# A change to a kernel

A Trainium2 kernel in raw Bass. Each change is traced through the code before it is run; then its result is given, and at the end why.

## The inputs

From the reference program:

~~~python
kernel_name = 'mk_xattn_ffn_d1_seqx_r4_c6fb13'
~~~

The reference program's inputs, by name, type and shape:

~~~text
x: float32 [4, 512, 256]
ctx_1024: float32 [4, 1024, 256]
L0_xattn_Wq: float32 [256, 256]
L0_xattn_bq: float32 [256]
L0_xattn_Wo: float32 [256, 256]
L0_xattn_bo: float32 [256]
L0_ffn_wg1: float32 [256, 64]
L0_ffn_bg1: float32 [64]
L0_ffn_wg2: float32 [64, 40]
L0_ffn_bg2: float32 [40]
L0_ffn_We: float32 [20, 256, 256]
L0_ffn_be: float32 [20, 256]
~~~

## The kernel

This version passes the check below. Parts that the changes do not touch are left out, as marked.

~~~python
from contextlib import ExitStack
import concourse.bass as bass
from concourse import mybir
ALU = mybir.AluOpType
ACT = mybir.ActivationFunctionType
AX_X = mybir.AxisListType.X
F32 = mybir.dt.float32
F32R = mybir.dt.float32r
U32 = mybir.dt.uint32
P = 128
B, L, S, D = 4, 512, 1024, 256
H = 16
E = D // H
KC = D // P
NX = 20
HID = D // 4
GH = 4
NG = H // GH
LT = L // P
ST = S // P
NT = B * LT
SCALE = float(E) ** -0.5
EPS = 1e-5
VW = E + 1
PAIRS = NX // 2
PER_GROUP = GH * S // (2 * KC * 2 * D)
LOADS = 8
RAW = 3
Q_SLABS = (0, 0, 1)
K_SLABS = (0, 1, 0)
MROW = 3 * E
HI, LO = 0, 1
TERMS = [(a, w, k) for a, w in ((HI, HI), (LO, HI), (HI, LO)) for k in range(KC)]
def wait(eng, sem, value):
    if not isinstance(value, int) or value > 0:
        eng.wait_ge(sem, value)
def mixed_kernel(nc, x, ctx_in, wq, bq, wo, bo, wg1, bg1, wg2, bg2, we, be, out):
    q_parts = nc.dram_tensor("q_parts", [B, 2, NG, GH, E, L], F32, kind="Internal").ap()
    k_parts = nc.dram_tensor("k_parts", [B, 2, NG, GH, E, S], F32, kind="Internal").ap()
    attn_rows = nc.dram_tensor("attn_rows", [B, L, D], F32, kind="Internal").ap()
    v_parts = nc.dram_tensor("v_parts", [B, NG, P, ST, GH * VW], F32, kind="Internal").ap()
    with ExitStack() as whole:
        def kept(name, shape, dt):
            return whole.enter_context(nc.sbuf_tensor(name, shape, dt))
        psum = whole.enter_context(nc.psum_tensor("psum", [P, 8, 512], F32))
        ident = kept("ident", [P, P], F32)
        wo_t = kept("wo_t", [P, 2, KC, D], F32R)
        wg1_t = kept("wg1_t", [P, 2, KC, P], F32R)
        w_t = kept("w_t", [P, PAIRS, 2, KC, 2 * D], F32R)
        k_stack = w_t[:, 0:NG * PER_GROUP].rearrange("p n a k d -> p (n a k d)").rearrange(
            "p (g j s) -> p g j s", g=NG, j=GH)
        v_stack = w_t[:, NG * PER_GROUP:PAIRS].rearrange("p n a k d -> p (n a k d)")[
            :, 0:NG * ST * GH * VW].bitcast(F32).rearrange("p (g t v) -> p g t v", g=NG, t=ST)
        q_stack = kept("q_stack", [P, NG, GH, L], F32R)
        zero_rows = kept("zero_rows", [2, L], F32)
        stack_loaded = [whole.enter_context(nc.semaphore(f"stack_loaded{g}")) for g in range(NG)]
        def load_stack(sp, b, g):
            for r, part in enumerate(Q_SLABS):
                sp.dma_start(q_stack[r * E:(r + 1) * E, g, :, :].bitcast(F32),
                             q_parts[b, part, g].rearrange("j e l -> e j l")).then_inc(stack_loaded[g], 16)
            for r, part in enumerate(K_SLABS):
                sp.dma_start(k_stack[r * E:(r + 1) * E, g, :, :].bitcast(F32),
                             k_parts[b, part, g].rearrange("j e s -> e j s")).then_inc(stack_loaded[g], 16)
            sp.dma_start(q_stack[MROW:MROW + 2, g, :, :].bitcast(F32),
                         zero_rows[:].unsqueeze(1).to_broadcast([2, GH, L])).then_inc(stack_loaded[g], 16)
            sp.dma_start(v_stack[:, g, :, :], v_parts[b, g]).then_inc(stack_loaded[g], 16)
        project(nc, psum, ident, wo_t, wg1_t, q_stack, k_stack, zero_rows, load_stack,
                x, ctx_in, wq, bq, wo, wg1, q_parts, k_parts, v_parts)
        attend_and_feed(nc, psum, ident, wo_t, wg1_t, w_t, q_stack, k_stack, v_stack, stack_loaded, load_stack,
                        attn_rows, x, bo, bg1, wg2, bg2, we, be, out)
def load_pair(sp, we, w_raw, raw_loaded, p):
    for i in range(2):
        sp.dma_start(w_raw[:, p % RAW, :, i, :], we[2 * p + i].rearrange("(k p) o -> p k o", p=P)).then_inc(
            raw_loaded[p % RAW], 16)
def project(nc, psum, ident, wo_t, wg1_t, q_stack, k_stack, zero_rows, load_stack,
            x, ctx_in, wq, bq, wo, wg1, q_parts, k_parts, v_parts):
    TILES = LT
    CH = S // L
    CHUNKS = CH + 1
    NTR = CHUNKS * KC
    TURNED = (0, 6, 0)
    PROJ, VALS = 2, (4, 6)
    with ExitStack() as ctx:
        def sb(name, shape, dt):
            return ctx.enter_context(nc.sbuf_tensor(name, shape, dt))
        def sem(name):
            return ctx.enter_context(nc.semaphore(name))
        w_nat = sb("w_nat", [P, 2, KC, D], F32)
        g_nat = sb("g_nat", [P, KC, P], F32)
        wq_t = sb("wq_t", [P, 2, KC, D], F32R)
        bq_col = sb("bq_col", [P, KC], F32)
        x_in = sb("x_in", [P, TILES, D], F32)
        c_in = [sb(f"c_in{i}", [P, TILES, D], F32) for i in range(CH)]
        stats = sb("stats", [P, TILES, 6], F32)
        mean_gap = sb("mean_gap", [P, TILES], F32)
        squares = sb("squares", [P, TILES], F32)
        gap_square = sb("gap_square", [P, TILES], F32)
        mean = sb("mean", [P, TILES], F32)
        var = sb("var", [P, TILES], F32)
        var_eps = sb("var_eps", [P, TILES], F32)
        minus_half = sb("minus_half", [P, TILES], F32)
        rstd = sb("rstd", [P, TILES], F32)
        one_row = sb("one_row", [2, P], F32)
        tok_t = [sb(f"tok_t{n}", [P, 2, KC, L], F32R) for n in range(CHUNKS)]
        k_full = [[sb(f"k_full{i}{c}", [P, L], F32) for c in range(KC)] for i in range(CH)]
        stage = [[sb(f"stage{n}{c}", [P, 2, L], F32R) for c in range(KC)] for n in range(CHUNKS)]
        v_stage = [sb(f"v_stage{i}", [P, NG, TILES, GH * VW], F32) for i in range(CH)]
        wq_loaded = sem("wq_loaded")
        consts_loaded = sem("consts_loaded")
        g_zeroed = sem("g_zeroed")
        g_loaded = sem("g_loaded")
        ident_zeroed = sem("ident_zeroed")
        ident_ready = sem("ident_ready")
        filled = sem("filled")
        cleared = sem("cleared")
        ones_set = sem("ones_set")
        wt_done = sem("wt_done")
        wt_hi = sem("wt_hi")
        wt_lo = sem("wt_lo")
        x_loaded = sem("x_loaded")
        c_loaded = [sem(f"c_loaded{i}") for i in range(CH)]
        stats_done = sem("stats_done")
        gap_done = sem("gap_done")
        squares_done = sem("squares_done")
        mean_ready = sem("mean_ready")
        square_done = sem("square_done")
        var_done = sem("var_done")
        eps_added = sem("eps_added")
        rstd_ready = sem("rstd_ready")
        norm_ready = sem("norm_ready")
        tok_done = sem("tok_done")
        tok_hi = sem("tok_hi")
        tok_lo = sem("tok_lo")
        proj_done = sem("proj_done")
        k_ready = sem("k_ready")
        proj_hi = sem("proj_hi")
        proj_lo = sem("proj_lo")
        stored = [[sem(f"stored{n}{c}") for c in range(KC)] for n in range(CHUNKS)]
        v_done = sem("v_done")
        v_ready = sem("v_ready")
        v_stored = [sem(f"v_stored{i}") for i in range(CH)]
        block = ctx.enter_context(nc.Block())
        @block.sync
        def _(sp):
            sp.dma_start(w_nat[:, 0], wq.rearrange("(c p) i -> p c i", p=P)).then_inc(wq_loaded, 16)
            sp.dma_start(bq_col[:], bq.rearrange("(c p) -> p c", p=P),
                         allow_slow_non_contiguous=True).then_inc(consts_loaded, 16)
            sp.dma_start(w_nat[:, 1], wo.rearrange("(c p) i -> p c i", p=P)).then_inc(consts_loaded, 16)
            sp.wait_ge(g_zeroed, 1)
            sp.dma_start(g_nat[:, :, 0:HID], wg1.rearrange("(k p) h -> p k h", p=P)).then_inc(g_loaded, 16)
            def store_parts(b, n):
                for c in range(KC):
                    sp.wait_ge(proj_lo, NTR * b + KC * n + c + 1)
                    for part in range(2):
                        src = stage[n][c][:, part, :].bitcast(F32)
                        rows = slice(c * P, (c + 1) * P)
                        if n == CH:
                            dst = q_parts[b, part].rearrange("g j e l -> (g j e) l")[rows, :]
                        else:
                            dst = k_parts[b, part].rearrange("g j e l -> (g j e) l")[rows, n * L:(n + 1) * L]
                        sp.dma_start(dst, src).then_inc(stored[n][c], 16)
            def store_values(b, i):
                sp.wait_ge(v_ready, 2 * TILES * b + TILES * (i + 1))
                dst = v_parts[b, :, :, i * TILES:(i + 1) * TILES, :].rearrange("g p t v -> p g t v")
                sp.dma_start(dst, v_stage[i][:]).then_inc(v_stored[i], 16)
            def batch(b):
                for i in range(CH):
                    store_parts(b, i)
                    store_values(b, i)
                store_parts(b, CH)
            def all_stored(batches):
                for n in range(CHUNKS):
                    for c in range(KC):
                        sp.wait_ge(stored[n][c], 2 * 16 * batches)
                for i in range(CH):
                    sp.wait_ge(v_stored[i], 16 * batches)
            batch(0)
            sp.wait_ge(cleared, 4)
            sp.dma_start(k_stack[MROW:MROW + 2].rearrange("p g j s -> p (g j s)").rearrange(
                "p (n l) -> p n l", l=P).bitcast(F32), one_row[:].unsqueeze(1).to_broadcast([2, NG * GH * S // P, P])
            ).then_inc(ones_set, 16)
            all_stored(1)
            load_stack(sp, 0, 0)
            with sp.Fori(1, B - 1) as b:
                batch(b)
            batch(B - 1)
            sp.wait_ge(ones_set, 16)
            all_stored(B)
        @block.gpsimd
        def _(pool):
            nc.gpsimd.memset(ident[:], 0.0).then_inc(ident_zeroed, 1)
            nc.gpsimd.memset(g_nat[:], 0.0).then_inc(g_zeroed, 1)
            pool.wait_ge(ident_zeroed, 1)
            nc.gpsimd.affine_select(out=ident[:], in_=ident[:], compare_op=ALU.not_equal, fill=1.0, base=0,
                                    pattern=[[-1, P]], channel_multiplier=1).then_inc(ident_ready, 1)
            nc.gpsimd.memset(minus_half[:], -0.5).then_inc(filled, 1)
            for i in range(CH):
                nc.gpsimd.memset(v_stage[i][:], 1.0).then_inc(filled, 1)
            pool.wait_ge(filled, 1)
            def batch(b):
                pool.wait_ge(eps_added, b + 1)
                nc.gpsimd.tensor_tensor(rstd[:], var_eps[:], minus_half[:], ALU.pow).then_inc(rstd_ready, 1)
            nc.gpsimd.memset(zero_rows[:], 0.0).then_inc(cleared, 1)
            nc.gpsimd.memset(one_row[:], 1.0).then_inc(cleared, 1)
            nc.gpsimd.memset(q_stack[:].bitcast(F32), 0.0).then_inc(cleared, 1)
            batch(0)
            nc.gpsimd.memset(k_stack[:].bitcast(F32), 0.0).then_inc(cleared, 1)
            with pool.Fori(1, B) as b:
                batch(b)
        @block.vector
        def _(dve):
            def split_weights(n, dst):
                dve.wait_ge(wt_hi, n + 1)
                src = psum[:, 2 + n, :].rearrange("p (k o) -> p k o", k=KC)
                nc.vector.tensor_tensor(dst[:, LO], src, dst[:, HI].bitcast(F32), ALU.subtract).then_inc(wt_lo, 1)
            def split_tok(b, n):
                for k in range(KC):
                    dve.wait_ge(tok_hi, NTR * b + KC * n + k + 1)
                    nc.vector.tensor_tensor(tok_t[n][:, LO, k, :], psum[:, TURNED[n] + k, :],
                                            tok_t[n][:, HI, k, :].bitcast(F32), ALU.subtract).then_inc(tok_lo, 1)
            def split_proj(b, n):
                for c in range(KC):
                    dve.wait_ge(proj_hi, NTR * b + KC * n + c + 1)
                    if n < CH:
                        nc.vector.tensor_tensor(stage[n][c][:, LO, :], k_full[n][c][:],
                                                stage[n][c][:, HI, :].bitcast(F32), ALU.subtract).then_inc(proj_lo, 1)
                    else:
                        nc.vector.scalar_tensor_tensor(
                            out=stage[n][c][:, LO, :], in0=psum[:, PROJ + c, :], scalar=bq_col[:, c:c + 1],
                            in1=stage[n][c][:, HI, :].bitcast(F32), op0=ALU.add, op1=ALU.subtract).then_inc(proj_lo, 1)
            def take_values(b, i):
                wait(dve, v_stored[i], 16 * b)
                for t in range(TILES):
                    dve.wait_ge(v_done, 2 * CH * b + 2 * i + t // 2 + 1)
                    dst = v_stage[i][:, :, t, :].rearrange("p g (j v) -> p g j v", j=GH)[:, :, :, 0:E]
                    src = psum[:, VALS[i] + t // 2, (t % 2) * D:(t % 2 + 1) * D]
                    nc.vector.tensor_copy(dst, src.rearrange("p (g j e) -> p g j e", g=NG, j=GH)).then_inc(v_ready, 1)
            def layer_norm(b):
                dve.wait_ge(x_loaded, 16 * (b + 1))
                for t in range(TILES):
                    nc.vector.bn_stats(stats[:, t, :], x_in[:, t, :]).then_inc(stats_done, 1)
                dve.wait_ge(stats_done, TILES * (b + 1))
                nc.vector.tensor_tensor(mean_gap[:], stats[:, :, 1], stats[:, :, 4], ALU.subtract).then_inc(gap_done, 1)
                nc.vector.tensor_tensor(squares[:], stats[:, :, 2], stats[:, :, 5], ALU.add).then_inc(squares_done, 1)
                dve.wait_ge(gap_done, b + 1)
                nc.vector.scalar_tensor_tensor(out=mean[:], in0=mean_gap[:], scalar=-0.5, in1=stats[:, :, 1],
                                               op0=ALU.mult, op1=ALU.add).then_inc(mean_ready, 1)
                nc.vector.scalar_tensor_tensor(out=gap_square[:], in0=mean_gap[:], scalar=0.25, in1=mean_gap[:],
                                               op0=ALU.mult, op1=ALU.mult).then_inc(square_done, 1)
                dve.wait_ge(squares_done, b + 1)
                dve.wait_ge(square_done, b + 1)
                nc.vector.scalar_tensor_tensor(out=var[:], in0=squares[:], scalar=1.0 / D, in1=gap_square[:],
                                               op0=ALU.mult, op1=ALU.add).then_inc(var_done, 1)
# ... lines 254 to 260 left out
            def batch(b, first):
                split_tok(b, 0)
                if not first:
                    split_proj(b - 1, 2)
                split_tok(b, 1)
                layer_norm(b)
                split_proj(b, 0)
                split_proj(b, 1)
                split_tok(b, 2)
                take_values(b, 0)
                take_values(b, 1)
            split_weights(0, wq_t)
            dve.wait_ge(consts_loaded, 32)
            dve.wait_ge(filled, CHUNKS)
            batch(0, True)
            with dve.Fori(1, B) as b:
                batch(b, False)
            split_proj(B - 1, 2)
            split_weights(1, wo_t)
            dve.wait_ge(wt_hi, 3)
            nc.vector.tensor_tensor(wg1_t[:, LO], g_nat[:], wg1_t[:, HI].bitcast(F32),
                                    ALU.subtract).then_inc(wt_lo, 1)
        @block.scalar
        def _(act):
            def load_tokens(b, n):
                src = x[b] if n == CH else ctx_in[b, n * L:(n + 1) * L, :]
                dst, done = (x_in, x_loaded) if n == CH else (c_in[n], c_loaded[n])
                act.dma_start(dst[:], src.rearrange("(t p) d -> p t d", p=P)).then_inc(done, 16)
            def round_weights(n, dst):
                act.wait_ge(wt_done, n + 1)
                src = psum[:, 2 + n, :].rearrange("p (k o) -> p k o", k=KC)
                nc.scalar.activation(dst[:, HI], src, ACT.Copy).then_inc(wt_hi, 1)
            def round_tok(b, n, last):
                for k in range(KC):
                    act.wait_ge(tok_done, NTR * b + KC * n + k + 1)
                    nc.scalar.activation(tok_t[n][:, HI, k, :], psum[:, TURNED[n] + k, :], ACT.Copy).then_inc(tok_hi, 1)
                if not last:
                    load_tokens(b + 1, n)
            def round_proj(b, n):
                for c in range(KC):
                    act.wait_ge(proj_done, NTR * b + KC * n + c + 1)
                    if n < CH:
                        wait(act, v_done, 2 * (CH * (b - 1) + n + 1))
                        wait(act, proj_lo, NTR * (b - 1) + KC * n + c + 1)
                        nc.scalar.activation(k_full[n][c][:], psum[:, PROJ + c, :], ACT.Identity,
                                             bias=bq_col[:, c:c + 1]).then_inc(k_ready, 1)
                for c in range(KC):
                    wait(act, stored[n][c], 2 * 16 * b)
                    if n < CH:
                        act.wait_ge(k_ready, KC * (CH * b + n) + c + 1)
                        nc.scalar.activation(stage[n][c][:, HI, :], k_full[n][c][:], ACT.Copy).then_inc(proj_hi, 1)
                    else:
                        nc.scalar.activation(stage[n][c][:, HI, :], psum[:, PROJ + c, :], ACT.Identity,
                                             bias=bq_col[:, c:c + 1]).then_inc(proj_hi, 1)
            def batch(b, first, last):
                round_tok(b, 0, last)
                if not first:
                    round_proj(b - 1, 2)
                round_tok(b, 1, last)
                round_proj(b, 0)
                round_proj(b, 1)
                round_tok(b, 2, last)
            for n in range(CHUNKS):
                load_tokens(0, n)
            round_weights(0, wq_t)
            act.wait_ge(consts_loaded, 32)
            batch(0, True, False)
            with act.Fori(1, B - 1) as b:
                batch(b, False, False)
            batch(B - 1, False, True)
            round_proj(B - 1, 2)
            round_weights(1, wo_t)
            act.wait_ge(g_loaded, 16)
            nc.scalar.activation(wg1_t[:, HI], g_nat[:], ACT.Copy).then_inc(wt_hi, 1)
        @block.tensor
        def _(pe):
            def turn_weights(n):
                for k in range(KC):
                    for c in range(KC):
                        last = nc.tensor.transpose(psum[:, 2 + n, k * D + c * P:k * D + (c + 1) * P],
                                                   w_nat[:, n, c, k * P:(k + 1) * P], ident[:])
                last.then_inc(wt_done, 1)
            def turn_tokens(b, n):
                if n == CH:
                    pe.wait_ge(norm_ready, TILES * (b + 1))
                    src = x_in
                    pe.wait_ge(tok_lo, NTR * b + KC)
                else:
                    pe.wait_ge(c_loaded[n], 16 * (b + 1))
                    src = c_in[n]
                    wait(pe, tok_lo, NTR * b)
                    if n == 1:
                        wait(pe, v_ready, TILES * CH * b)
                for k in range(KC):
                    for t in range(TILES):
                        last = nc.tensor.transpose(psum[:, TURNED[n] + k, t * P:(t + 1) * P],
                                                   src[:, t, k * P:(k + 1) * P], ident[:])
                    last.then_inc(tok_done, 1)
            def projections(b, n):
                pe.wait_ge(tok_lo, NTR * b + KC * (n + 1))
                for c in range(KC):
                    if n == 0:
                        wait(pe, proj_lo, NTR * b - KC + c + 1)
                    else:
                        pe.wait_ge(k_ready, KC * (CH * b + n - 1) + c + 1)
                    for m, (a, w, k) in enumerate(TERMS):
                        last = nc.tensor.matmul(psum[:, PROJ + c, :], wq_t[:, w, k, c * P:(c + 1) * P],
                                                tok_t[n][:, a, k, :], start=(m == 0), stop=(m == len(TERMS) - 1))
                    last.then_inc(proj_done, 1)
            def values(b, i):
                pe.wait_ge(k_ready, KC * (CH * b + i + 1))
                for pr in range(2):
                    wait(pe, v_ready, TILES * (CH * (b - 1) + i) + 2 * (pr + 1))
                    for t in (2 * pr, 2 * pr + 1):
                        for c in range(KC):
                            at = (t % 2) * D + c * P
                            last = nc.tensor.transpose(psum[:, VALS[i] + pr, at:at + P],
                                                       k_full[i][c][:, t * P:(t + 1) * P], ident[:])
                    last.then_inc(v_done, 1)
            def batch(b, first):
                turn_tokens(b, 0)
                if not first:
                    projections(b - 1, 2)
                turn_tokens(b, 1)
                projections(b, 0)
                projections(b, 1)
                turn_tokens(b, 2)
                values(b, 0)
                values(b, 1)
            pe.wait_ge(ident_ready, 1)
            pe.wait_ge(wq_loaded, 16)
            turn_weights(0)
            pe.wait_ge(wt_lo, 1)
            batch(0, True)
            with pe.Fori(1, B) as b:
                batch(b, False)
            projections(B - 1, 2)
            pe.wait_ge(consts_loaded, 32)
            pe.wait_ge(proj_lo, NTR * B)
            turn_weights(1)
def attend_and_feed(nc, psum, ident, wo_t, wg1_t, w_t, q_stack, k_stack, v_stack, stack_loaded, load_stack,
                    attn_rows, x, bo, bg1, wg2, bg2, we, be, out):
    ITEMS = LT * GH * 2
    PB = 2
    LAG = 1
    TOP = 8
    EXPERT, TURNED, LOGITS = 0, 4, 5
    SUMS, FIRST_SUMS = (6, 7), (6, 5)
    PER = 2 * LT
    with ExitStack() as ctx:
        def sb(name, shape, dt):
            return ctx.enter_context(nc.sbuf_tensor(name, shape, dt))
        def sem(name):
            return ctx.enter_context(nc.semaphore(name))
        probs = sb("probs", [P, PB, GH, L], F32)
        max_part = sb("max_part", [P, 2, GH, LT, 2], F32)
        neg_max = sb("neg_max", [P, GH, LT], F32)
        max_split = sb("max_split", [P, 2, GH, LT], F32R)
        max_rows = sb("max_rows", [2 * GH * LT, P], F32)
        o_raw = sb("o_raw", [P, L], F32)
        recip = sb("recip", [P, LT, GH], F32)
        attn_out = sb("attn_out", [P, 2, GH, LT, E], F32)
        w_raw = sb("w_raw", [P, RAW, KC, 2, D], F32)
        total = sb("total", [P, NT, D], F32)
        attn = [q_stack[:, 1, 2 * i:2 * i + 2].rearrange("p j l -> p (j l)").bitcast(F32).rearrange(
            "p (t d) -> p t d", t=LT) for i in range(2)]
        x_again = sb("x_again", [P, LT, D], F32)
        x_bias = sb("x_bias", [P, LT, D], F32)
        attn_t = sb("attn_t", [P, 2, KC, L], F32R)
        x2_norm = sb("x2_norm", [P, LT, D], F32)
        x2_t = [sb("x2_t", [P, 2, KC, L], F32R), q_stack[:, 0].rearrange("p (a k) l -> p a k l", a=2)]
        hidden = sb("hidden", [HID, L], F32)
        bo_row = sb("bo_row", [P, D], F32)
        bg1_col = sb("bg1_col", [HID, 1], F32)
        wg2_sb = sb("wg2_sb", [HID, NX], F32)
        bg2_row = sb("bg2_row", [P, NX], F32)
        be_sb = sb("be_sb", [NX, D], F32)
        stats2 = sb("stats2", [P, LT, 6], F32)
        moments2 = sb("moments2", [P, LT, 2], F32)
        var2 = sb("var2", [P, LT], F32)
        minus_half2 = sb("minus_half2", [P, LT], F32)
        rstd2 = sb("rstd2", [P, LT], F32)
        iota_x = sb("iota_x", [P, NX], F32)
        logits = sb("logits", [P, LT, NX], F32)
        shifted = sb("shifted", [P, LT, NX], F32)
        neg_top = sb("neg_top", [P, LT], F32)
        exps = sb("exps", [P, LT, NX], F32)
        exp_sum = sb("exp_sum", [P, LT], F32)
        sum_inv = sb("sum_inv", [P, LT], F32)
        route_probs = sb("route_probs", [P, LT, NX], F32)
        top = sb("top", [P, LT, TOP], F32)
        top_at = sb("top_at", [P, LT, TOP], U32)
        top_at_f = sb("top_at_f", [P, LT, 2], F32)
        picked = sb("picked", [P, 2, LT, NX], F32)
        gates = sb("gates", [P, 2, LT, NX], F32)
        gates_t = o_raw[0:NX]
        scores_done = sem("scores_done")
        scores_read = sem("scores_read")
        max_ready = sem("max_ready")
        hi_ready = sem("hi_ready")
        split_ready = sem("split_ready")
        max_turned = sem("max_turned")
        max_copied = sem("max_copied")
        max_placed = sem("max_placed")
        keyed_done = sem("keyed_done")
        exp_done = sem("exp_done")
        out_done = sem("out_done")
        out_copied = sem("out_copied")
        out_turned = sem("out_turned")
        recip_ready = sem("recip_ready")
        out_ready = sem("out_ready")
        attn_stored = [sem(f"attn_stored{i}") for i in range(2)]
        raw_loaded = [sem(f"raw_loaded{i}") for i in range(RAW)]
        small_loaded = sem("small_loaded")
        bo_loaded = sem("bo_loaded")
        consts_ready = sem("consts_ready")
        x_loaded = sem("x2_loaded")
        attn_loaded = [sem(f"attn_loaded{i}") for i in range(2)]
        bias_added = sem("bias_added")
        w_hi = sem("w_hi")
        w_lo = sem("w_lo")
        at_done = sem("at_done")
        at_hi = sem("at_hi")
        at_lo = sem("at_lo")
        proj_done = sem("oproj_done")
        total_ready = sem("total_ready")
        stats_done = sem("stats2_done")
        moments_done = sem("moments2_done")
        eps_added = sem("eps2_added")
        rstd_ready = sem("rstd2_ready")
        norm_ready = sem("norm2_ready")
        x2_done = sem("x2_done")
        x2_hi = sem("x2_hi")
        x2_lo = sem("x2_lo")
        hidden_done = sem("hidden_done")
        hidden_ready = sem("hidden_ready")
        logits_done = sem("logits_done")
        logits_ready = sem("logits_ready")
        neg_top_ready = sem("neg_top_ready")
        shifted_ready = sem("shifted_ready")
        exps_ready = sem("exps_ready")
        sum_ready = sem("sum_ready")
        inv_ready = sem("inv_ready")
        probs_ready = sem("probs_ready")
        top_ready = sem("top_ready")
        at_ready = sem("at_ready")
        at_f_ready = sem("at_f_ready")
        picked_ready = sem("picked_ready")
        gates_ready = sem("gates_ready")
        gates_turned = sem("gates_turned")
        gates_copied = sem("gates_copied")
        bias_done = sem("bias_done")
        bias_in = sem("bias_in")
        expert_done = sem("expert_done")
        expert_in = sem("expert_in")
        out_stored = sem("out_stored")
        KEYED, MAXB, OUTB = 0, 4, 7
        TURN_OUT, TURN_MAX = LAG, 5
        EXTRAS = (0, TURN_OUT, TURN_MAX, ST - 1)
        FIRST = ITEMS * 3 // 2
        def slot(st, i):
            return MAXB + (4 * st + i + sum(e < st for e in EXTRAS)) % 3
        TURN_ATTENTION, PROJECT_OUT, TURN_NORM, HIDE = (2, 5), (2, 7), (3, 4), (3, 6)
        ROUNDED = ((1, 3), (1, 4), (2, 3))
        SMALL = 4
        def pairs(eng, one, first, last):
            if last - first == 1:
                one(first)
            else:
                with eng.Fori(first, last) as p:
                    one(p)
        block = ctx.enter_context(nc.Block())
        @block.gpsimd
        def _(pool):
            pool.dma_start(bo_row[:], bo.partition_broadcast(P)).then_inc(bo_loaded, 16)
            nc.gpsimd.memset(minus_half2[:], -0.5).then_inc(consts_ready, 1)
            nc.gpsimd.iota(iota_x[:], pattern=[[1, NX]], base=0, channel_multiplier=0,
                           allow_small_or_imprecise_dtypes=True).then_inc(consts_ready, 1)
            pool.wait_ge(consts_ready, 1)
            pool.wait_ge(bo_loaded, 16)
            def add_bias(c):
                pool.wait_ge(x_loaded, 16 * (c + 1))
                wait(pool, total_ready, 2 * c)
                nc.gpsimd.tensor_tensor(x_bias[:], x_again[:],
                                        bo_row[:].unsqueeze(1).to_broadcast([P, LT, D]), ALU.add).then_inc(bias_added, 1)
            def split_weights(p):
                pool.wait_ge(w_hi, p + 1)
                nc.gpsimd.tensor_tensor(w_t[:, p, LO], w_raw[:, p % RAW].rearrange("p k i o -> p k (i o)"),
                                        w_t[:, p, HI].bitcast(F32), ALU.subtract).then_inc(w_lo, 1)
            def invert(c):
                pool.wait_ge(eps_added, c + 1)
                nc.gpsimd.tensor_tensor(rstd2[:], var2[:], minus_half2[:], ALU.pow).then_inc(rstd_ready, 1)
            split_weights(0)
            split_weights(1)
            add_bias(0)
            split_weights(2)
            invert(0)
            add_bias(1)
            for p in range(RAW, PAIRS // 2):
                split_weights(p)
            invert(1)
            for p in range(PAIRS // 2, PAIRS):
                split_weights(p)
                if p == PAIRS // 2:
                    add_bias(2)
            for c in range(2, B):
                invert(c)
                if c + 1 < B:
                    add_bias(c + 1)
        @block.sync
        def _(sp):
            def place_max(count, g):
                sp.wait_ge(max_copied, count)
                for part in range(2):
                    sp.dma_start(q_stack[MROW + part:MROW + part + 1, g, :, :].bitcast(F32),
                                 max_rows[part * GH * LT:(part + 1) * GH * LT, :]).then_inc(max_placed, 16)
            def load_attn(c):
                for i in range(2):
                    sp.wait_ge(attn_stored[i], 16 * NG // 2 * (c + 1))
                wait(sp, at_done, KC * (c - 1))
                sp.dma_start(attn[c % 2][:], attn_rows[c].rearrange("(t p) d -> p t d", p=P)).then_inc(
                    attn_loaded[c % 2], 16)
            def load_x(c):
                wait(sp, bias_added, c)
                sp.dma_start(x_again[:], x[c].rearrange("(t p) d -> p t d", p=P)).then_inc(x_loaded, 16)
            def load_weights(p):
                sp.wait_ge(w_lo, p - RAW + 1)
                load_pair(sp, we, w_raw, raw_loaded, p)
            for g in range(1, NG):
                load_stack(sp, 0, g)
            place_max(1, 0)
            for p in range(RAW):
                load_pair(sp, we, w_raw, raw_loaded, p)
            load_x(0)
            sp.dma_start(bg1_col[:], bg1.rearrange("(h o) -> h o", o=1), allow_slow_non_contiguous=True).then_inc(small_loaded, 16)
            sp.dma_start(wg2_sb[:], wg2[:, 0:NX]).then_inc(small_loaded, 16)
            sp.dma_start(bg2_row[:], bg2[0:NX].partition_broadcast(P)).then_inc(small_loaded, 16)
            sp.dma_start(be_sb[:], be).then_inc(small_loaded, 16)
            def batch(b, last):
                for g in range(NG):
                    if last and g == 2:
                        sp.wait_ge(out_done, ST * (NG * b + 2))
                        load_attn(0)
                        load_weights(RAW)
                        load_weights(RAW + 1)
                    if not (last and g == NG - 1):
                        place_max(NG * b + g + 2, (g + 1) % NG)
                    if not last:
                        sp.wait_ge(out_done, ST * (NG * b + g + 1))
                        load_stack(sp, b + 1, g)
                    sp.wait_ge(out_ready, NG * b + g + 1)
                    rows = attn_rows[b].rearrange("l d -> (l d)").rearrange(
                        "(h p x) -> p h x", h=H, p=P)[:, g * GH:(g + 1) * GH, :]
                    sp.dma_start(rows, attn_out[:, g % 2].rearrange("p j t e -> p j (t e)")).then_inc(attn_stored[g % 2], 16)
            batch(0, False)
            with sp.Fori(1, B - 1) as b:
                batch(b, False)
            batch(B - 1, True)
            load_attn(1)
            load_x(1)
            load_attn(2)
            load_weights(RAW + 2)
            load_x(2)
            load_weights(RAW + 3)
            load_attn(3)
            for p in range(RAW + 4, PAIRS):
                load_weights(p)
            load_x(3)
            for c in range(B):
                sp.wait_ge(expert_in, PER * PAIRS * (c + 1))
                sp.dma_start(out[c].rearrange("(t p) d -> p t d", p=P),
                             total[:, LT * c:LT * (c + 1), :]).then_inc(out_stored, 16)
            sp.wait_ge(out_stored, 16 * B)
        @block.scalar
        def _(act):
            def copy_max(count, bank):
                act.wait_ge(max_turned, count)
                wait(act, max_placed, 32 * (count - 1))
                nc.scalar.activation(max_rows[:], psum[0:2 * GH * LT, bank, 0:P], ACT.Copy).then_inc(max_copied, 1)
            def copy_out(count):
                act.wait_ge(out_done, ST * count)
                wait(act, out_turned, count - 1)
                nc.scalar.activation(o_raw[:], psum[:, OUTB, :], ACT.Copy).then_inc(out_copied, 1)
            def batch(b, first, last):
                for g in range(NG):
                    for st in range(ST):
                        step = ST * (NG * b + g) + st
                        for i in range(2):
                            act.wait_ge(keyed_done, 2 * step + i + 1)
                            if i == 0:
                                wait(act, out_done, step - PB + 1)
                            nc.scalar.activation(
                                probs[:, st % PB, 2 * i:2 * i + 2, :], psum[:, KEYED + 2 * i:KEYED + 2 * i + 2, :],
                                ACT.Exp, scale=SCALE).then_inc(exp_done, 1)
                        if st == LAG - 1 and not (first and g == 0):
                            copy_out(NG * b + g)
                        if st == TURN_MAX and not (last and g == NG - 1):
                            copy_max(NG * b + g + 2, slot(TURN_MAX, 4))
                        if last and (g, st) in ROUNDED:
                            round_weights(ROUNDED.index((g, st)))
            def round_weights(p):
                act.wait_ge(raw_loaded[p % RAW], 32 * (p // RAW + 1))
                act.wait_ge(out_done, ST * (NG * (B - 1) + min(p // PER_GROUP + 1, NG)))
                nc.scalar.activation(w_t[:, p, HI], w_raw[:, p % RAW].rearrange("p k i o -> p k (i o)"),
                                     ACT.Copy).then_inc(w_hi, 1)
            def round_attention(c):
                wait(act, proj_done, 2 * c)
                for k in range(KC):
                    act.wait_ge(at_done, KC * c + k + 1)
                    nc.scalar.activation(attn_t[:, HI, k, :], psum[:, TURNED + k, :], ACT.Copy).then_inc(at_hi, 1)
            def round_norm(c):
                wait(act, expert_done, LT * PAIRS * (c - 1))
                wait(act, hidden_done, c - 1)
                for k in range(KC):
                    act.wait_ge(x2_done, KC * c + k + 1)
                    nc.scalar.activation(x2_t[c % 2][:, HI, k, :], psum[:, TURNED + k, :], ACT.Copy).then_inc(x2_hi, 1)
            def gelu(c):
                act.wait_ge(hidden_done, c + 1)
                wait(act, logits_done, c)
                nc.scalar.activation(hidden[:], psum[0:HID, SUMS[0], :], ACT.Gelu, bias=bg1_col[:]).then_inc(hidden_ready, 1)
            def exp(c):
                act.wait_ge(shifted_ready, c + 1)
                nc.scalar.activation(exps[:], shifted[:], ACT.Exp).then_inc(exps_ready, 1)
            def copy_gates(c):
                act.wait_ge(gates_turned, c + 1)
                wait(act, bias_done, 2 * c)
                nc.scalar.activation(gates_t, psum[0:NX, TURNED, :], ACT.Copy).then_inc(gates_copied, 1)
# ... lines 688 to 714 left out
        def _(dve):
            def reduce(n, group, i, bank):
                dve.wait_ge(scores_done, n + 1)
                nc.vector.tensor_reduce(max_part[:, group % 2, i // 2 % GH, i // 8, i % 2:i % 2 + 1],
                                        psum[:, bank, :], AX_X, ALU.max).then_inc(scores_read, 1)
# ... lines 720 to 729 left out
            def normalise(count, b, g, bank):
                dve.wait_ge(out_turned, count)
                turned = psum[:, bank, :].rearrange("p (t j e) -> p t j e", t=LT, j=GH)
                nc.vector.reciprocal(recip[:], turned[:, :, :, E]).then_inc(recip_ready, 1)
                dve.wait_ge(recip_ready, count)
                wait(dve, attn_stored[g % 2], 16 * (NG // 2 * b + g // 2))
                dst = attn_out[:, g % 2].rearrange("p j t e -> p t j e")
                nc.vector.tensor_tensor(dst, turned[:, :, :, 0:E],
                                        recip[:].unsqueeze(3).to_broadcast([P, LT, GH, E]), ALU.mult).then_inc(out_ready, 1)
            def round_here(done, c, dst, hi_made):
                for k in range(KC):
                    dve.wait_ge(done, KC * c + k + 1)
                    nc.vector.tensor_copy(dst[:, HI, k, :], psum[:, TURNED + k, :]).then_inc(hi_made, 1)
            def split_attention(c):
                for k in range(KC):
                    dve.wait_ge(at_hi, KC * c + k + 1)
                    nc.vector.tensor_tensor(attn_t[:, LO, k, :], psum[:, TURNED + k, :],
                                            attn_t[:, HI, k, :].bitcast(F32), ALU.subtract).then_inc(at_lo, 1)
# ... lines 748 to 763 left out
            def norm(c):
                dve.wait_ge(rstd_ready, c + 1)
                wait(dve, x2_done, KC * c)
                for t in range(LT):
                    nc.vector.tensor_scalar(x2_norm[:, t, :], total[:, LT * c + t, :], moments2[:, t, 0:1],
                                            rstd2[:, t:t + 1], ALU.subtract, ALU.mult).then_inc(norm_ready, 1)
            def split_norm(c):
                for k in range(KC):
                    dve.wait_ge(x2_hi, KC * c + k + 1)
                    nc.vector.tensor_tensor(x2_t[c % 2][:, LO, k, :], psum[:, TURNED + k, :],
                                            x2_t[c % 2][:, HI, k, :].bitcast(F32), ALU.subtract).then_inc(x2_lo, 1)
# ... lines 775 to 836 left out
            def batch(b, first, last):
                for g in range(NG):
                    for st in range(ST):
                        step, step_in = ST * (NG * b + g) + st, ST * g + st
                        ahead = 1 if st < ST // 2 else 2
                        if not (last and g + ahead >= NG):
                            for i in range(4):
                                reduce(FIRST + 4 * step + i, g + ahead, (FIRST + 4 * step_in + i) % ITEMS, slot(st, i))
                        if st == TURN_OUT and not (first and g == 0):
                            normalise(NG * b + g, b, g - 1, slot(TURN_OUT, 4))
                        if st == 3 and not (last and g == NG - 1):
                            split_max(NG * b + g + 2, g + 1)
                        if last and (g, st) == TURN_ATTENTION:
                            round_here(at_done, 0, attn_t, at_hi)
                            split_attention(0)
                        if last and (g, st) == PROJECT_OUT:
                            residual(0)
                            norm(0)
                        if last and (g, st) == TURN_NORM:
                            round_here(x2_done, 0, x2_t[0], x2_hi)
                            split_norm(0)
# ... lines 858 to 868 left out
                def run(first, last):
                    pairs(dve, lambda p: experts(c, p), first, last)
# ... lines 871 to 900 left out
        def _(pe):
            def scores(g, i, bank):
                t, j, half = i // 8, i // 2 % GH, i % 2
                nc.tensor.matmul(psum[:, bank, :], q_stack[:, g, j, t * P:(t + 1) * P],
                                 k_stack[:, g, j, half * 512:(half + 1) * 512], start=True,
                                 stop=True).then_inc(scores_done, 1)
            def turn_max(count, bank):
                pe.wait_ge(split_ready, count)
                nc.tensor.transpose(psum[0:2 * GH * LT, bank, 0:P], max_split[:].rearrange(
                    "p a j t -> p (a j t)").bitcast(F32), ident[:]).then_inc(max_turned, 1)
            def turn_out(count, bank):
                pe.wait_ge(out_copied, count)
                queries = o_raw[:].rearrange("c (p t) -> c p t", t=LT)
                for t in range(LT):
                    last = nc.tensor.transpose(psum[:, bank, t * P:(t + 1) * P], queries[:, :, t], ident[:])
                last.then_inc(out_turned, 1)
            def keyed(step, g, st, i):
                if not (isinstance(step, int) and step == 0):
                    pe.wait_ge(exp_done, 2 * step + i - 1)
                for j in (2 * i, 2 * i + 1):
                    last = nc.tensor.matmul(psum[:, KEYED + j, :], k_stack[:, g, j, st * P:(st + 1) * P],
                                            q_stack[:, g, j, :], start=True, stop=True)
                last.then_inc(keyed_done, 1)
            def weigh(step, g, st):
                pe.wait_ge(exp_done, 2 * (step + 1))
                for j in range(GH):
                    last = nc.tensor.matmul(psum[32 * j:32 * j + VW, OUTB, :], v_stack[:, g, st, j * VW:(j + 1) * VW],
                                            probs[:, st % PB, j, :], start=(st == 0), stop=(st == ST - 1),
                                            skip_group_check=True)
                last.then_inc(out_done, 1)
            def turn_attention(c):
# ... lines 932 to 937 left out
                for k in range(KC):
                    for t in range(LT):
                        last = nc.tensor.transpose(psum[:, TURNED + k, t * P:(t + 1) * P],
                                                   attn[c % 2][:, t, k * P:(k + 1) * P], ident[:])
                    last.then_inc(at_done, 1)
            def project_out(c):
                pe.wait_ge(at_lo, KC * (c + 1))
                for h in range(2):
# ... lines 946 to 948 left out
                    for u in range(2):
                        t = 2 * h + u
                        for m, (a, w, k) in enumerate(TERMS):
                            last = nc.tensor.matmul(psum[:, (SUMS if c else FIRST_SUMS)[h], u * D:(u + 1) * D],
                                                    attn_t[:, a, k, t * P:(t + 1) * P], wo_t[:, w, k, :],
                                                    start=(m == 0), stop=(m == len(TERMS) - 1))
                    last.then_inc(proj_done, 1)
            def turn_norm(c):
# ... lines 957 to 959 left out
                for k in range(KC):
                    for t in range(LT):
                        last = nc.tensor.transpose(psum[:, TURNED + k, t * P:(t + 1) * P],
                                                   x2_norm[:, t, k * P:(k + 1) * P], ident[:])
                    last.then_inc(x2_done, 1)
            def hide(c):
                pe.wait_ge(x2_lo, KC * (c + 1))
                for m, (a, w, k) in enumerate(TERMS):
                    last = nc.tensor.matmul(psum[:, SUMS[0], :], wg1_t[:, w, k, :], x2_t[c % 2][:, a, k, :],
                                            start=(m == 0), stop=(m == len(TERMS) - 1))
                last.then_inc(hidden_done, 1)
            def score(c):
                pe.wait_ge(hidden_ready, c + 1)
                for t in range(LT):
                    last = nc.tensor.matmul(psum[:, LOGITS, t * NX:(t + 1) * NX], hidden[:, t * P:(t + 1) * P],
                                            wg2_sb[:], start=True, stop=True)
                last.then_inc(logits_done, 1)
            def turn_gates(c):
                pe.wait_ge(gates_ready, c + 1)
                for t in range(LT):
                    last = nc.tensor.transpose(psum[0:NX, TURNED, t * P:(t + 1) * P], gates[:, c % 2, t, :], ident[:])
                last.then_inc(gates_turned, 1)
            def bias(c):
# ... lines 983 to 1001 left out
            pe.wait_ge(stack_loaded[0], 16 * LOADS)
            nc.tensor.matmul(psum[:, OUTB, :], q_stack[:, 0, 0, 0:P], q_stack[:, 0, 0, :], start=True, stop=True)
            for i in range(ITEMS):
                wait(pe, scores_read, i - 2)
# ... lines 1006 to 1011 left out
            def batch(b, first, last):
                for g in range(NG):
                    for st in range(ST):
                        step = ST * (NG * b + g) + st
                        if st == 0:
                            pe.wait_ge(max_placed, 32 * (NG * b + g + 1))
                        ahead = 1 if st < ST // 2 else 2
                        maxima = not (last and g + ahead >= NG)
                        if maxima and st == ST // 2:
                            pe.wait_ge(stack_loaded[(g + 2) % NG], 16 * LOADS * (b + 1 + (g + 2) // NG))
                        def item(i):
                            if not maxima:
                                return
                            n = FIRST + 4 * step + i
                            if (st - 1) % ST in EXTRAS and i < 2:
                                pe.wait_ge(scores_read, n - 1)
                            elif (st - 1) % ST in EXTRAS and i == 2:
                                if st == TURN_OUT + 1:
                                    wait(pe, out_ready, NG * b + g)
                                if st == TURN_MAX + 1:
                                    pe.wait_ge(max_copied, NG * b + g + 2)
                            else:
                                pe.wait_ge(scores_read, n - 2)
                            scores((g + ahead) % NG, (FIRST + 4 * (ST * g + st) + i) % ITEMS, slot(st, i))
                        keyed(step, g, st, 0)
                        item(0)
                        keyed(step, g, st, 1)
                        item(1)
                        item(2)
                        if not (first and g == 0 and st < LAG):
                            if st == LAG:
                                wait(pe, out_copied, NG * b + g)
                            weigh(step - LAG, (g if st >= LAG else g - 1) % NG, (st - LAG) % ST)
                        item(3)
                        if st == TURN_OUT and not (first and g == 0):
                            if maxima:
                                pe.wait_ge(scores_read, FIRST + 4 * step + 2)
                            else:
                                pe.wait_ge(out_ready, NG * b + g - 1)
                            turn_out(NG * b + g, slot(TURN_OUT, 4))
                        if st == TURN_MAX and not (last and g == NG - 1):
                            if maxima:
                                pe.wait_ge(scores_read, FIRST + 4 * step + 2)
                            turn_max(NG * b + g + 2, slot(TURN_MAX, 4))
                        if last and (g, st) == TURN_ATTENTION:
                            turn_attention(0)
                        if last and (g, st) == PROJECT_OUT:
                            project_out(0)
                        if last and (g, st) == TURN_NORM:
                            turn_norm(0)
                        if last and (g, st) == HIDE:
                            hide(0)
# ... lines 1064 to 1072 left out
                def run(first, last):
                    pairs(pe, lambda p: experts(c, p), first, last)
# ... lines 1075 to 1099 left out
_INS = ['x', 'ctx_1024', 'L0_xattn_Wq', 'L0_xattn_bq', 'L0_xattn_Wo', 'L0_xattn_bo', 'L0_ffn_wg1', 'L0_ffn_bg1',
        'L0_ffn_wg2', 'L0_ffn_bg2', 'L0_ffn_We', 'L0_ffn_be']
_OUT = ((B, L, D), 'float32')
def kernel(**inputs):
# ... lines 1104 to 1109 left out
    for name in _INS:
        a = _np.ascontiguousarray(inputs[name])
        arrays[f"in_{name}_dram"] = a
        args.append(nc.dram_tensor(f"in_{name}_dram", a.shape, _mybir.dt.from_np(a.dtype), kind="ExternalInput").ap())
    args.append(nc.dram_tensor("out_dram", _OUT[0], _mybir.dt.from_np(_np.dtype(_OUT[1])), kind="ExternalOutput").ap())
# ... lines 1115 to 1118 left out
~~~

## The check

Each version is built for the chip and then run in the instruction-level simulator with its race detector on. The run must end, and the outputs must be finite and agree with the reference within bounds. A version can fail by a data race, a semaphore race, a deadlock, NaN or inf, wrong values, a read of memory that it has not written, or a refusal by the build. The simulator fills memory that was never written with NaN and refuses most reads of bytes that still belong to an earlier tile.

## Change 1, to the kernel above

~~~diff
--- before.py
+++ after.py
@@ -64,15 +64,23 @@
             sp.dma_start(q_stack[MROW:MROW + 2, g, :, :].bitcast(F32),
                          zero_rows[:].unsqueeze(1).to_broadcast([2, GH, L])).then_inc(stack_loaded[g], 16)
             sp.dma_start(v_stack[:, g, :, :], v_parts[b, g]).then_inc(stack_loaded[g], 16)
-        project(nc, psum, ident, wo_t, wg1_t, q_stack, k_stack, zero_rows, load_stack,
+        stored = [[whole.enter_context(nc.semaphore(f"stored{n}{c}")) for c in range(KC)] for n in range(S // L + 1)]
+        v_stored = [whole.enter_context(nc.semaphore(f"v_stored{i}")) for i in range(S // L)]
+        def wait_stored(sp, batches):
+            for by_chunk in stored:
+                for done in by_chunk:
+                    sp.wait_ge(done, 2 * 16 * batches)
+            for done in v_stored:
+                sp.wait_ge(done, 16 * batches)
+        project(nc, psum, ident, wo_t, wg1_t, q_stack, k_stack, zero_rows, load_stack, stored, v_stored, wait_stored,
                 x, ctx_in, wq, bq, wo, wg1, q_parts, k_parts, v_parts)
         attend_and_feed(nc, psum, ident, wo_t, wg1_t, w_t, q_stack, k_stack, v_stack, stack_loaded, load_stack,
-                        attn_rows, x, bo, bg1, wg2, bg2, we, be, out)
+                        wait_stored, attn_rows, x, bo, bg1, wg2, bg2, we, be, out)
 def load_pair(sp, we, w_raw, raw_loaded, p):
     for i in range(2):
         sp.dma_start(w_raw[:, p % RAW, :, i, :], we[2 * p + i].rearrange("(k p) o -> p k o", p=P)).then_inc(
             raw_loaded[p % RAW], 16)
-def project(nc, psum, ident, wo_t, wg1_t, q_stack, k_stack, zero_rows, load_stack,
+def project(nc, psum, ident, wo_t, wg1_t, q_stack, k_stack, zero_rows, load_stack, stored, v_stored, wait_stored,
             x, ctx_in, wq, bq, wo, wg1, q_parts, k_parts, v_parts):
     TILES = LT
     CH = S // L
@@ -135,10 +143,8 @@
         k_ready = sem("k_ready")
         proj_hi = sem("proj_hi")
         proj_lo = sem("proj_lo")
-        stored = [[sem(f"stored{n}{c}") for c in range(KC)] for n in range(CHUNKS)]
         v_done = sem("v_done")
         v_ready = sem("v_ready")
-        v_stored = [sem(f"v_stored{i}") for i in range(CH)]
         block = ctx.enter_context(nc.Block())
         @block.sync
         def _(sp):
@@ -168,24 +174,17 @@
                     store_parts(b, i)
                     store_values(b, i)
                 store_parts(b, CH)
-            def all_stored(batches):
-                for n in range(CHUNKS):
-                    for c in range(KC):
-                        sp.wait_ge(stored[n][c], 2 * 16 * batches)
-                for i in range(CH):
-                    sp.wait_ge(v_stored[i], 16 * batches)
             batch(0)
             sp.wait_ge(cleared, 4)
             sp.dma_start(k_stack[MROW:MROW + 2].rearrange("p g j s -> p (g j s)").rearrange(
                 "p (n l) -> p n l", l=P).bitcast(F32), one_row[:].unsqueeze(1).to_broadcast([2, NG * GH * S // P, P])
             ).then_inc(ones_set, 16)
-            all_stored(1)
+            wait_stored(sp, 1)
             load_stack(sp, 0, 0)
             with sp.Fori(1, B - 1) as b:
                 batch(b)
             batch(B - 1)
             sp.wait_ge(ones_set, 16)
-            all_stored(B)
         @block.gpsimd
         def _(pool):
             nc.gpsimd.memset(ident[:], 0.0).then_inc(ident_zeroed, 1)
@@ -399,7 +398,7 @@
             pe.wait_ge(proj_lo, NTR * B)
             turn_weights(1)
 def attend_and_feed(nc, psum, ident, wo_t, wg1_t, w_t, q_stack, k_stack, v_stack, stack_loaded, load_stack,
-                    attn_rows, x, bo, bg1, wg2, bg2, we, be, out):
+                    wait_stored, attn_rows, x, bo, bg1, wg2, bg2, we, be, out):
     ITEMS = LT * GH * 2
     PB = 2
     LAG = 1
@@ -588,6 +587,7 @@
                 load_pair(sp, we, w_raw, raw_loaded, p)
             for g in range(1, NG):
                 load_stack(sp, 0, g)
+            wait_stored(sp, B)
             place_max(1, 0)
             for p in range(RAW):
                 load_pair(sp, we, w_raw, raw_loaded, p)
~~~

### Trace

1. Hunks in order.
 - In `mixed_kernel`: `stored[n][c]` (3 x 2) and `v_stored[i]` (2) are now entered on `whole`. A helper `wait_stored(sp, batches)` is added, and the calls to `project` and `attend_and_feed` carry the new arguments.
 - `project` signature: takes `stored, v_stored, wait_stored`.
 - Semaphore list of `project`: the two local definitions go.
 - Sync block of `project`: the local `all_stored` goes. `all_stored(1)` becomes `wait_stored(sp, 1)`, and the final `all_stored(B)` is removed.
 - `attend_and_feed` signature: takes `wait_stored`.
 - Its sync block: `wait_stored(sp, B)` comes after the loads of groups 1 to 3 and before `place_max(1, 0)`.

2. Names and counts. `S // L + 1` = 3 equals `CHUNKS`, and `S // L` = 2 equals `CH`. The helper waits for `2 * 16 * batches` on each `stored` and `16 * batches` on each `v_stored`, as the old one did. Each batch issues two part stores per (n, c), so 32 per batch and 128 after four; `v_stored[i]` gets 16 per batch and 64 after four. The thresholds agree with the increments.

3. Can `wait_stored(sp, 1)` be met by increments of a later batch? It stands after `batch(0)` and before the `Fori(1, B - 1)`, so only batch 0's stores have been issued. Value 32 needs both part stores in full, and 16 needs the whole value store. At B = 4 the values 128 and 64 are the totals, so every store must have landed. No ambiguity of increments there.

4. Are the DRAM reads still ordered? In the second block `load_stack(sp, 0, g)` for g = 1, 2, 3 reads `q_parts[0]`, `k_parts[0]` and `v_parts[0]`. Those were stored in batch 0, which `wait_stored(sp, 1)` covers. `load_stack(sp, b + 1, g)` reads batches 1 to 3 and is issued inside `batch`, after `wait_stored(sp, B)` on the same sequencer. DRAM is closed by those two waits.

5. Deadlock? The moved wait depends only on stores already issued in the first block. The loads ahead of it wait on nothing in the new block. PE waits for `stack_loaded`, and for `max_placed` only later. No cycle appears.

6. The removed `all_stored(B)` also held the first block open until the last stores had finished reading `stage` and `v_stage`. Those tensors belong to `project`'s ExitStack and are freed on return, after which `attend_and_feed` allocates its own. Do new tensors land on them? The kept bytes per partition are `ident` 512, `wo_t` 4096, `wg1_t` 2048, `w_t` 81920, `q_stack` 32768 and `zero_rows` 2048: 123392 in all. `project` adds about 88 KB and `attend_and_feed` over 80 KB. The sum exceeds the roughly 208 KiB that the Trainium skill's page "SBUF — State Buffer" gives as usable, so the two sets must share bytes.

7. Offsets after the kept part, in allocation order, small tensors rounded to 32 bytes.
 - `project`: `w_nat` 4096, `g_nat` 1024, `wq_t` 4096, `bq_col` 32, `x_in` 4096, `c_in` 8192, `stats` 96, eight small ones 256, `one_row` 512, to 22400. Three `tok_t` of 8192 reach 46976, four `k_full` of 2048 reach 55168, six `stage` of 4096 reach 79744. `v_stage0` (4352) is 79744 to 84096 and `v_stage1` runs to 88448.
 - `attend_and_feed`: `probs` to 16384, `max_part` 16640, `neg_max` 16704, `max_split` 16832, `max_rows` 17344, `o_raw` 19392, `recip` 19456, `attn_out` 21504, `w_raw` 33792, `total` 50176, `x_again` 54272, `x_bias` 58368, `attn_t` 66560, `x2_norm` 70656, `x2_t` 78848, `hidden` 80896, `bo_row` 81920.
 - Then `bg1_col`, `wg2_sb`, `bg2_row`, `be_sb`, `stats2`, `moments2` and `var2` bring `minus_half2` to about 83328 and `iota_x` to about 83392.

 Without rounding `v_stage0` is 79592 to 83944, and `bo_row`, `minus_half2` and `iota_x` still fall inside it.

8. Which of these writes precede the moved wait? `probs` is written after `keyed_done`, and `keyed` follows `pe.wait_ge(max_placed, 32 * ...)`, whose DMAs are issued after `wait_stored(sp, B)`; that is ordered. `w_raw`, `x_again`, `bg1_col`, `wg2_sb`, `bg2_row` and `be_sb` are loaded by sync after the wait; ordered too. `max_part` to `max_rows` sit at 16384 to 17344, over the old `c_in0`, not over a store's source.

9. The Pool queue remains. Its block opens with `pool.dma_start(bo_row[:], bo.partition_broadcast(P))`, `nc.gpsimd.memset(minus_half2[:], -0.5)` and `nc.gpsimd.iota(iota_x[:], ...)`. None has a wait in front, and nothing there depends on sync's `wait_stored`. They write into the bytes of `v_stage0`.

10. Is the last store of `v_stage0` otherwise known to be finished? It is `sp.dma_start(dst, v_stage[i][:]).then_inc(v_stored[i], 16)` with b = 3, i = 0. The waits on `v_stored[0]` are DVE's `wait(dve, v_stored[i], 16 * b)`, at most 48 for b = 3, sync's 16 after batch 0, and the moved 64. So 48 proves batches 0 to 2 only; the fourth increment is not awaited by anyone before the Pool writes.

11. Does sync's later progress imply completion? After that store it issues `store_parts(3, 1)`, `store_values(3, 1)` and `store_parts(3, 2)`, then waits `ones_set` 16, which belongs to the `k_stack` DMA issued in batch 0. The skill's page "DMA: Bandwidth & Descriptors" states that the full completion increment is the ordering an author has, and that completion is not FIFO per issuing engine. Whatever meeting of engines the end of the block makes, the printed lines contain no wait for that DMA. The Trainium skill does not say that leaving a block drains DMAs.

12. Remaining places. The loads of `k_stack` and `q_stack` touch kept memory, and the ones row is awaited by `ones_set` before the block ends. `stage` bytes, 55168 to 79744, are met by `x_again`'s tail and by `x_bias` to `hidden`. `add_bias(0)` waits for `x_loaded`, issued after the moved wait, so that is closed. The left-out lines of `split_max`, `layer_norm` and the DVE and PE prologues are not needed for the finding.

13. Weighing: the DRAM side, the counts and the freedom from deadlock hold. One open pair remains: the batch 3 store reading `v_stage0`, against Pool's unguarded writes of `bo_row`, `minus_half2` and `iota_x` at the same bytes. The store may well finish early in time, but nothing orders the pair, and the race detector is expected to report it ahead of any wrong value. The forecast is a data race.

Verdict before the run: it fails with a data race (chance of passing: 14 in 100).

### Result

The version failed with a data race.

~~~text
RaceCondition: Single-core race (core 0)
WRITE(bo_row) without proper synchronization with prior op READ(v_stage0) that updates v_stored0 to 64, but this WRITE only waited on v_stored0 >= 48. Both are SDMA packets (numbered per (queue, engine) ring, over the whole run, in the order their producers registered them): prior is packets on HWDGE queue of SP (qSPDynamicHW) engines 0,1,2,3,4,5,6,7,8,9,10,11,12,13,14,15 (#59 on engine 0); current is packets on SWDGE queue 0 (qPoolDynamic) engines 0,1,2,3,4,5,6,7,8,9,10,11,12,13,14,15 (#0 on engine 0): different DMA queues, and nothing but a waited semaphore orders packets across queues. Reme [cut]
Prior Instruction I-209 :  SP DMACopy wait:S[v_ready]>=28 out=[dt.float32@v_parts_set+835584:[[544, 128], [69632, 4], [1, 272]]] in=[dt.float32@v_stage0_set:[[1088, 128], [272, 4], [1, 272]]] queue=qSPDynamicHW mode=Copy oob_is_err=True cce_op=AluOpType.bypass single_packet=False ant_dge_precooked=True  update:S[v_stored0]+=16
Current Instruction I-950 :  PL DMACopy out=[dt.float32@bo_row_set:[[256, 128], [1, 256]]] in=[dt.float32@in_L0_xattn_bo_dram_set:[[0, 128], [1, 256]]] queue=qPoolDynamic mode=Copy oob_is_err=True cce_op=AluOpType.bypass single_packet=False ant_dge_precooked=False  update:S[bo_loaded]+=16
~~~

## Trying a fix

Steps 9 and 10 found this: the WRITE is I-950 on `bo_row`, the READ I-209 on `v_stage0`; only `v_stored0` >= 48 is known, not 64. Pool needs its own `wait_stored(pool, B)` before `bo_row`; that also guards `minus_half2` and `iota_x` and keeps the moved wait.

~~~diff
--- before.py
+++ after.py
@@ -532,4 +532,5 @@
         @block.gpsimd
         def _(pool):
+            wait_stored(pool, B)
             pool.dma_start(bo_row[:], bo.partition_broadcast(P)).then_inc(bo_loaded, 16)
             nc.gpsimd.memset(minus_half2[:], -0.5).then_inc(consts_ready, 1)
~~~

At 64 on both `v_stored` and 128 on each `stored`, every store has finished reading before Pool's three writes. All those stores are already issued in the first block, so the added waits cannot deadlock. The remaining risk is an early write to the old `stage` or `v_stage` bytes in a left-out DVE or ACT prologue; the printed writers there come after sync's wait, so a pass is likely. Chance of passing: 88 in 100.

The patched version passed the check.

The patched version passed: with Pool's own `wait_stored(pool, B)` the reported pair is ordered, and the patched version was not run on a chip. It cures the fault and keeps sync's moved wait. It orders more than Pool's opening needs, since those three writes touch only `v_stage0`. It gives up the overlap of those instructions with the last stores. In the forecast "come after sync's wait" is false for `bo_row`, `minus_half2` and `iota_x`, which follow Pool's wait.

## Why change 1 failed

The deciding rule comes from the message and from the Trainium skill's page "DMA: Bandwidth & Descriptors": only a waited completion semaphore orders DMAs on different queues. Before the change, `all_stored(B)` at the end of the first sync block gave that order before the source bytes were reused. A chip could be harmed too: a late store would copy the new bytes into `v_parts`. That was not run.

The trace in hindsight. Step 10 decided it, with the overlap from step 7; the sums there recount correctly. The result settles step 11's doubt whether the block end orders the store: the checker credits only 48.

Step 12 is false in "met by `x_again`'s tail": `x_again` spans 50176 to 54272 and ends below `stage` at 55168, so the first overlap is `x_bias`. Step 11 is false in "issued in batch 0": the ones DMA follows `batch(0)`.

Step 9's further writes, `minus_half2` and `iota_x`, were not named in the message. The patched version does not have that fault, since both follow `wait_stored(pool, B)` on the Pool queue.

To carry over. When a wait for DMA stores is moved past the point where their source buffers are freed, list every engine's first writes to the reused bytes and check that each is ordered behind the moved wait or behind another wait for the full count of the stores that read those bytes, not only those of the engine that now holds the moved wait.
